# A change to a kernel

A Trainium2 kernel in raw Bass. Each change is traced through the code before it is run; then its result is given, and at the end why.

## The inputs

From the reference program:

~~~python
kernel_name = 'mk_xattn_ffn_d1_seqx_r8_46d296'
~~~

The reference program's inputs, by name, type and shape:

~~~text
x: float32 [4, 256, 128]
ctx_1024: float32 [4, 1601, 128]
L0_xattn_Wq: float32 [128, 128]
L0_xattn_bq: float32 [128]
L0_xattn_Wk: float32 [128, 128]
L0_xattn_bk: float32 [128]
L0_xattn_Wv: float32 [128, 128]
L0_xattn_bv: float32 [128]
L0_ffn_router_weight: float32 [8, 128]
L0_ffn_router_bias: float32 [8]
L0_ffn_gate_up_proj: float32 [8, 128, 512]
L0_ffn_gate_up_bias: float32 [8, 512]
L0_ffn_down_proj: float32 [8, 256, 128]
L0_ffn_down_bias: float32 [8, 128]
~~~

## The kernel

This version passes the check below. Parts that the changes do not touch are left out, as marked.

~~~python
import numpy as np
import concourse.bass as bass
from concourse import mybir
from contextlib import ExitStack
F32 = mybir.dt.float32
F32R = mybir.dt.float32r
ALU = mybir.AluOpType
ACT = mybir.ActivationFunctionType
AX = mybir.AxisListType
BATCHES, QUERIES, DIM = 4, 256, 128
KEYS = 1601
EXPERTS, HIDDEN, TOP_K = 8, 256, 2
P = 128
TILES = BATCHES * QUERIES // P
TPB = QUERIES // P
KT_FULL = KEYS // P
KT = KT_FULL + 1
K_REST = KEYS - KT_FULL * P
KEYS_EVEN = KEYS + KEYS % 2
SCALE = float(1.0 / np.sqrt(DIM).astype(np.float32))
CLIP = 100.0
EPS = 1e-5
ALPHA, LIMIT = 1.702, 7.0
E_BASE = float(np.float32(np.e))
_CW = KEYS // 4 // 2 * 2
SCORE_CHUNKS = [(c * _CW, _CW, _CW) for c in range(3)] + [(3 * _CW, KEYS - 3 * _CW, KEYS_EVEN - 3 * _CW)]
NCH = len(SCORE_CHUNKS)
PREP = [(0, 2), (2, 3), (5, 3)]
CTX_GROUPS = [(t, min(4, KT - t)) for t in range(0, KT, 4)]
PT_GROUPS = [(t, min(2, KT - t)) for t in range(0, KT, 2)]
CTX_FIRST = 4
PAIRS = EXPERTS // 2
WARM_UP = 10
HALF = TILES // 2
HTOK = HALF * P
STEPS = 2 * EXPERTS
PAIR_STEPS = [(0, 0), (1, 0), (0, 1), (1, 1)]
def _transpose_bank_uses():
    order = [("ctx", 0, g) for g in range(len(CTX_GROUPS))]
    for b in range(BATCHES + 1):
        for ctx_part, pt_part in (((0, 1), (0, 1, 2, 3)), ((2, 3), (4, 5, 6))):
            order += [("ctx", b + 1, g) for g in ctx_part if b + 1 < BATCHES]
            order += [("pt", b - 1, g) for g in pt_part if b >= 1]
    seen, found = [0, 0], {}
    for kind, b, g in order:
        found[kind, b, g] = (g % 2, seen[g % 2])
        seen[g % 2] += 1
    return found, seen
T_USE, T_TOTAL = _transpose_bank_uses()
def build(nc, x, ctx_in, att_w, more_w, rows, gu, dn, db, out):
    es = ExitStack()
    with es:
        def sb(name, shape, dt=F32):
            return es.enter_context(nc.sbuf_tensor(name, shape, dt))
        def sem(name):
            return es.enter_context(nc.semaphore(name))
        x_sb = sb("x_sb", [P, TILES, DIM])
        ctx_sb = [sb(f"ctx_sb{b}", [P, KT, DIM]) for b in range(BATCHES)]
        att_sb = sb("att_sb", [P, 2 * DIM + 2])
        wq_sb, wkT_sb, bqk_sb = att_sb[:, 0:DIM], att_sb[:, DIM:2 * DIM], att_sb[:, 2 * DIM:2 * DIM + 2]
        more_sb = sb("more_sb", [P, DIM + EXPERTS + EXPERTS * 4])
        wv_sb, wr_sb, gub_sb = more_sb[:, 0:DIM], more_sb[:, DIM:DIM + EXPERTS], more_sb[:, DIM + EXPERTS:]
        rows_sb = sb("rows_sb", [P, DIM + EXPERTS])
        bv_sb, rb_sb = rows_sb[:, 0:DIM], rows_sb[:, DIM:DIM + EXPERTS]
        bqs_sb = sb("bqs_sb", [P, 1])
        gu_sb = sb("gu_sb", [P, EXPERTS * 2 * HIDDEN])
        gub1_sb = sb("gub1_sb", [P, EXPERTS * 4])
        dn_sb = sb("dn_sb", [P, EXPERTS * 2 * DIM])
        db_sb = sb("db_sb", [EXPERTS, DIM])
        ident = sb("ident", [P, P])
        before = sb("before", [P, EXPERTS, EXPERTS])
# ... lines 72 to 78 left out
        shift = sb("shift", [P, TILES])
        xn = sb("xn", [P, TILES, DIM])
        stats2 = sb("stats2", [P, TILES, 6])
        mv2 = sb("mv2", [P, TILES, 2])
        ve2 = sb("ve2", [P, TILES])
        rstd2 = sb("rstd2", [P, TILES])
        xn2 = sb("xn2", [P, TILES, DIM])
        xT = sb("xT", [P, TILES * P])
        qT = sb("qT", [P, TILES * P])
        g_hi = sb("g_hi", [P, TILES * P], F32R)
        g_lo = sb("g_lo", [P, TILES * P], F32R)
        clip_hi = sb("clip_hi", [P, TILES])
        row_max = sb("row_max", [P, TILES, NCH + 1])
        neg_max = sb("neg_max", [P, TILES])
        row_sum = sb("row_sum", [P, TILES])
        inv_sum = sb("inv_sum", [P, TILES])
        ct_hi = [sb(f"ct_hi{i}", [P, KEYS_EVEN], F32R) for i in range(2)]
        ct_lo = [sb(f"ct_lo{i}", [P, KEYS_EVEN], F32R) for i in range(2)]
        sc = sb("sc", [P, TPB, KEYS_EVEN])
        pr = sb("pr", [P, 2, TPB, KEYS_EVEN])
        pT = sb("pT", [P, KT, TPB * P])
        oT = sb("oT", [P, TPB * P])
        xb = sb("xb", [P, TILES, DIM])
        x1 = sb("x1", [P, TILES, DIM])
        x2_hi = sb("x2_hi", [P, TILES * P], F32R)
        x2_lo = sb("x2_lo", [P, TILES * P], F32R)
# ... lines 105 to 107 left out
        lmax = sb("lmax", [P, TILES])
        ex = sb("ex", [P, TILES, EXPERTS])
        esum = sb("esum", [P, TILES])
        esum_inv = sb("esum_inv", [P, TILES])
        prob = sb("prob", [P, TILES, EXPERTS])
        beats = sb("beats", [P, HALF * EXPERTS, EXPERTS])
        ties = sb("ties", [P, HALF * EXPERTS, EXPERTS])
        rank = sb("rank", [P, TILES, EXPERTS])
        w_route = sb("w_route", [P, TILES, EXPERTS])
        w_scaled = sb("w_scaled", [P, TILES * EXPERTS])
        wT = sb("wT", [EXPERTS, TILES * P])
        w_hi = [sb(f"w_hi{i}", [P, 2 * HIDDEN], F32R) for i in range(2)]
        w_lo = [sb(f"w_lo{i}", [P, 2 * HIDDEN], F32R) for i in range(2)]
        gate = sb("gate", [P, 2, 2, HTOK])
        up = sb("up", [P, 2, 2, HTOK])
        act_t = [old[:].rearrange("p (c t) -> p c t", c=2) for old in (xT, qT)]
        y_sb = xn2[:].rearrange("p (k t) d -> p k (t d)", k=2)
        out_sb = xn
        S = [es.enter_context(nc.psum_tensor(f"S{i}", [P, 512], F32)) for i in range(4)]
        T = [es.enter_context(nc.psum_tensor(f"T{i}", [P, 512], F32)) for i in range(2)]
        O = es.enter_context(nc.psum_tensor("O", [P, 512], F32))
        M = es.enter_context(nc.psum_tensor("M", [P, 512], F32))
        BIAS = (O, M)
        bq_scaled = sem("bq_scaled")
        x0_in, x1_in, att_in, more_in = sem("x0_in"), sem("x1_in"), sem("att_in"), sem("more_in")
        ctx_in_s = [sem(f"ctx_in{b}") for b in range(BATCHES)]
        ctx_first_in = sem("ctx_first_in")
        rows_in, db_in, gu_in, dn_in, out_done = sem("rows_in"), sem("db_in"), sem("gu_in"), sem("dn_in"), sem("out_done")
        const_ready = sem("const_ready")
        pad_ready = sem("pad_ready")
        blank_ready = sem("blank_ready")
        var_ready, rstd_ready, xn_ready = sem("var_ready"), sem("rstd_ready"), sem("xn_ready")
        shift_ready = sem("shift_ready")
        stats2_ready, mv2_ready = sem("stats2_ready"), sem("mv2_ready")
        var2_ready, rstd2_ready, xn2_ready = sem("var2_ready"), sem("rstd2_ready"), sem("xn2_ready")
        xT_done, xT_copied, q_done, q_copied = sem("xT_done"), sem("xT_copied"), sem("q_done"), sem("q_copied")
        g_done, g_hi_ready, g_lo_ready = sem("g_done"), sem("g_hi_ready"), sem("g_lo_ready")
        t_done, t_free = [sem("t_done0"), sem("t_done1")], [sem("t_free0"), sem("t_free1")]
        ct_hi_ready = sem("ct_hi_ready")
        s_done, s_free = sem("s_done"), sem("s_free")
        negmax_ready, clipped, p_ready = sem("negmax_ready"), sem("clipped"), sem("p_ready")
        o_done, oT_copied, v_done, x1_ready = sem("o_done"), sem("oT_copied"), sem("v_done"), sem("x1_ready")
        xb_ready, inv_ready = sem("xb_ready"), sem("inv_ready")
        x2_done, x2_hi_ready, x2_lo_ready = sem("x2_done"), sem("x2_hi_ready"), sem("x2_lo_ready")
        r_done, logit_ready, ldiff_ready, exp_ready = sem("r_done"), sem("logit_ready"), sem("ldiff_ready"), sem("exp_ready")
        lmax_ready, esum_ready, esum_inv_ready = sem("lmax_ready"), sem("esum_ready"), sem("esum_inv_ready")
        prob_ready, beats_ready, route_ready = sem("prob_ready"), sem("beats_ready"), sem("route_ready")
        chain = sem("chain")
        w_ready = sem("w_ready")
        w_hi_ready = sem("w_hi_ready")
        gub1_ready = sem("gub1_ready")
        gu_done, gate_copied, up_copied = sem("gu_done"), sem("gate_copied"), sem("up_copied")
        silu_ready, up_clipped, act_ready = sem("silu_ready"), sem("up_clipped"), sem("act_ready")
        y_done, y_scaled, y_added = sem("y_done"), sem("y_scaled"), sem("y_added")
# ... lines 162 to 164 left out
        block = es.enter_context(nc.Block())
        x_v = x.rearrange("b (t p) d -> p (b t) d", p=P)
        out_v = out.rearrange("b (t p) d -> p (b t) d", p=P)
        SETUP_CONSTS = 6
        @block.sync
        def _(sp):
            sp.dma_start(x_sb[:, 0:TPB], x_v[:, 0:TPB]).then_inc(x0_in, 16)
            sp.dma_start(x_sb[:, TPB:TILES], x_v[:, TPB:TILES]).then_inc(x1_in, 16)
            for b in range(BATCHES):
                full = ctx_in[b, 0:KT_FULL * P, :].rearrange("(p t) d -> p t d", t=KT_FULL)
                if b == 0:
                    sp.dma_start(ctx_sb[b][:, 0:CTX_FIRST, :], full[:, 0:CTX_FIRST, :]).then_inc(ctx_first_in, 16)
                    full = full[:, CTX_FIRST:, :]
                sp.dma_start(ctx_sb[b][:, KT_FULL - full.shape[1]:KT_FULL, :], full).then_inc(ctx_in_s[b], 16)
                sp.dma_start(ctx_sb[b][0:K_REST, KT_FULL, :], ctx_in[b, KT_FULL * P:KEYS, :]).then_inc(ctx_in_s[b], 16)
                if b == 0:
                    sp.dma_start(rows_sb[:], rows.partition_broadcast(P)).then_inc(rows_in, 16)
                    sp.dma_start(more_sb[:], more_w).then_inc(more_in, 16)
            sp.dma_start(gu_sb[:].rearrange("p (e n) -> p e n", e=EXPERTS), gu.rearrange("e h n -> h e n")).then_inc(gu_in, 16)
            sp.dma_start(dn_sb[:].rearrange("p (e c h) -> p e c h", e=EXPERTS, c=2),
                         dn.rearrange("e (c p) h -> p e c h", p=P)).then_inc(dn_in, 16)
            sp.dma_start(db_sb[:], db).then_inc(db_in, 16)
            sp.wait_ge(first_half_ready, 1)
            sp.dma_start(out_v[:, 0:HALF], out_sb[:, 0:HALF]).then_inc(out_done, 16)
            for t in range(HALF, TILES, 2):
                sp.wait_ge(out_ready, t - HALF + 2)
                sp.dma_start(out_v[:, t:t + 2], out_sb[:, t:t + 2]).then_inc(out_done, 16)
            sp.wait_ge(out_done, 48)
        @block.gpsimd
        def _(pool):
            nc.gpsimd.memset(ident[:], 0.0).then_inc(const_ready, 1)
# ... lines 196 to 199 left out
            def inverse_root(dst, src, n, ready, k, then):
                pool.wait_ge(ready, k)
                nc.gpsimd.tensor_tensor(dst, src, minus_half[:, 0:n], ALU.pow).then_inc(then, 1)
            inverse_root(rstd[:, 0:TPB], ve[:, 0:TPB], TPB, var_ready, 1, rstd_ready)
            for j in range(1, len(PREP)):
                t0, n = PREP[j]
                inverse_root(rstd[:, t0:t0 + n], ve[:, t0:t0 + n], n, var_ready, j + 1, rstd_ready)
# ... lines 207 to 214 left out
            pool.wait_ge(rows_in, 16)
            nc.gpsimd.tensor_tensor(xb[:], x_sb[:], bv_sb.unsqueeze(1).to_broadcast([P, TILES, DIM]),
                                    ALU.add).then_inc(xb_ready, 1)
            def router_exponentials(b):
                s = slice(b * TPB, (b + 1) * TPB)
                pool.wait_ge(ldiff_ready, b + 1)
                nc.gpsimd.tensor_tensor(ex[:, s, :], e_base[:].rearrange("p (t e) -> p t e", e=EXPERTS),
                                        logit[:, s, :], ALU.pow).then_inc(exp_ready, 1)
            for b in range(BATCHES):
                s = slice(b * TPB, (b + 1) * TPB)
                inverse_root(rstd2[:, s], ve2[:, s], TPB, var2_ready, b + 1, rstd2_ready)
            for b in range(HALF // TPB, BATCHES):
                router_exponentials(b)
            def add_expert(step, k):
                _, h = PAIR_STEPS[k]
                pool.wait_ge(y_scaled, step + 1)
                acc = x1[:, h * HALF:(h + 1) * HALF, :].rearrange("p t d -> p (t d)")
                if not isinstance(step, int) or step >= 1:
                    pool.wait_ge(y_added, step)
                nc.gpsimd.tensor_tensor(acc, acc, y_sb[:, k % 2, :], ALU.add).then_inc(y_added, 1)
# ... lines 235 to 246 left out
        def _(act):
            act.dma_start(att_sb[:], att_w).then_inc(att_in, 16)
            act.wait_ge(pad_ready, 1)
            nc.scalar.activation(neg_max[:, 0:1], inv_sum[:, 0:1], ACT.Exp)
            def evict_q(j):
                t0, n = PREP[j]
                act.wait_ge(q_done, j + 1)
                act.wait_ge(bq_scaled, 1)
                nc.scalar.activation(qT[:, t0 * P:(t0 + n) * P], M[:, 0:n * P], ACT.Identity, bias=bqs_sb[:],
                                     scale=SCALE).then_inc(q_copied, 1)
            def normalise(j):
                t0, n = PREP[j]
                act.wait_ge(shift_ready, j)
                for t in range(t0, t0 + n):
                    ins = nc.scalar.activation(xn[:, t, :], x_sb[:, t, :], ACT.Identity, bias=shift[:, t:t + 1],
                                               scale=rstd[:, t:t + 1])
                ins.then_inc(xn_ready, 1)
            def copy_xT(j):
                t0, n = PREP[j]
                act.wait_ge(xT_done, j + 1)
                nc.scalar.activation(xT[:, t0 * P:(t0 + n) * P], M[:, 0:n * P], ACT.Copy).then_inc(xT_copied, 1)
            def split_g(j):
                t0, n = PREP[j]
                act.wait_ge(g_done, j + 1)
                nc.scalar.activation(g_hi[:, t0 * P:(t0 + n) * P], M[:, 0:n * P], ACT.Copy).then_inc(g_hi_ready, 1)
            def split_ctx(b, g):
                t0, n = CTX_GROUPS[g]
                bank, before_it = T_USE["ctx", b, g]
                w = min(n * P, KEYS - t0 * P)
                act.wait_ge(t_done[bank], before_it + 1)
                nc.scalar.activation(ct_hi[b % 2][:, t0 * P:t0 * P + w], T[bank][:, 0:w], ACT.Copy).then_inc(ct_hi_ready, 1)
            def exponentials(b, q):
                n = b * TPB + q
                act.wait_ge(clipped, n + 1)
                act.wait_ge(negmax_ready, n + 1)
                nc.scalar.activation(pr[:, b % 2, q, 0:KEYS], sc[:, q, 0:KEYS], ACT.Exp, bias=neg_max[:, n:n + 1],
                                     accum_out=row_sum[:, n:n + 1]).then_inc(p_ready, 1)
            def copy_pT(b, g):
                t0, n = PT_GROUPS[g]
                bank, before_it = T_USE["pt", b, g]
                rows = P if t0 < KT_FULL else K_REST
                act.wait_ge(t_done[bank], before_it + 1)
                nc.scalar.activation(pT[0:rows, t0:t0 + n, :].rearrange("p t q -> p (t q)"), T[bank][0:rows, 0:n * TPB * P],
                                     ACT.Copy).then_inc(t_free[bank], 1)
            def copy_oT(b):
                act.wait_ge(o_done, b + 1)
                nc.scalar.activation(oT[:], O[:, 0:TPB * P], ACT.Copy).then_inc(oT_copied, 1)
            def split_x2(b):
                act.wait_ge(x2_done, b + 1)
                nc.scalar.activation(x2_hi[:, b * QUERIES:(b + 1) * QUERIES], M[:, 0:QUERIES], ACT.Copy).then_inc(x2_hi_ready, 1)
            copy_xT(0)
            split_ctx(0, 0)
# ... lines 299 to 315 left out
            exponentials(0, 1)
            for b in range(1, BATCHES):
                if b + 1 < len(PREP):
                    copy_xT(b + 1)
                for g in range(4):
                    copy_pT(b - 1, g)
                if b + 1 < len(PREP):
                    evict_q(b + 1)
                if b + 1 < BATCHES:
                    split_ctx(b + 1, 2)
                    split_ctx(b + 1, 3)
                if b >= 2:
                    split_x2(b - 2)
                exponentials(b, 0)
                if b + 1 < len(PREP):
                    split_g(b + 1)
                for g in range(4, len(PT_GROUPS)):
                    copy_pT(b - 1, g)
                exponentials(b, 1)
                copy_oT(b - 1)
                if b + 2 < BATCHES:
                    split_ctx(b + 2, 0)
                    split_ctx(b + 2, 1)
            last = BATCHES - 1
            act.wait_ge(ldiff_ready, HALF // TPB)
            nc.scalar.activation(ex[:, 0:HALF, :], logit[:, 0:HALF, :], ACT.Exp).then_inc(exp_ready, 1)
            def ups(step, k, col, ih):
                act.wait_ge(gu_done, step * 4 + 2 * ih + 2)
                if not isinstance(step, int) or step >= 2:
                    act.wait_ge(act_ready, step * 2 - 2)
                nc.scalar.activation(up[:, k % 2, ih, :], S[2 * ih + 1][:], ACT.Identity,
                                     bias=gub1_sb[:, bass.ds(col + 2 + ih, 1)]).then_inc(up_copied, 1)
            def silus(step, k, ih):
                act.wait_ge(gate_copied, step * 2 + ih + 1)
                nc.scalar.activation(gate[:, k % 2, ih, :], gate[:, k % 2, ih, :], ACT.Silu,
                                     scale=ALPHA).then_inc(silu_ready, 1)
            def expert(step, k, col):
                for ih in range(2):
                    ups(step, k, col, ih)
                    silus(step, k, ih)
            def split_w_hi(step, k, e):
                act.wait_ge(gu_done, step * 4 + 4)
                nc.scalar.activation(w_hi[k % 2][:], gu_sb[:, bass.ds(e * (2 * HIDDEN), 2 * HIDDEN)],
                                     ACT.Copy).then_inc(w_hi_ready, 1)
            def copy_wT(h):
                act.wait_ge(wT_done, h + 1)
                nc.scalar.activation(wT[:, h * HTOK:(h + 1) * HTOK], BIAS[h][0:EXPERTS, :], ACT.Copy).then_inc(wT_copied, 1)
            def scale_y(step, k, e):
                _, h = PAIR_STEPS[k]
                act.wait_ge(y_done, step + 1)
                if not isinstance(step, int) or step >= 2:
                    act.wait_ge(y_added, step - 1)
                for t in range(HALF):
                    n = h * HALF + t
                    ins = nc.scalar.activation(y_sb[:, k % 2, t * DIM:(t + 1) * DIM], T[k % 2][:, t * DIM:(t + 1) * DIM],
                                               ACT.Copy, scale=w_scaled[:, bass.ds(e * TILES + n, 1)])
                ins.then_inc(y_scaled, 1)
            for g in range(3):
                copy_pT(last, g)
            act.wait_ge(gub1_ready, 1)
            ups(0, 0, 0, 0)
            copy_pT(last, 3)
# ... lines 378 to 391 left out
            for k in range(4):
                e, h = PAIR_STEPS[k]
                act.wait_ge(route_ready, h + 1)
                scale_y(k, k, e)
                s = k + 2
                e, h = PAIR_STEPS[s % 4]
                expert(s, s % 4, (s // 4 * 2 + e) * 4)
                if h == 1:
                    split_w_hi(s, s, 2 + e)
            with act.Fori(1, PAIRS - 1) as i:
                for k in range(4):
                    scale_y(i * 4 + k, k, i * 2 + PAIR_STEPS[k][0])
# ... lines 404 to 418 left out
        def _(dve):
            links = [0]
            def link(ins):
                links[0] += 1
                ins.then_inc(chain, 1)
                dve.wait_ge(chain, links[0])
            def moments(src, st, m, v, t0, n, then, negated=None):
                for t in range(t0, t0 + n):
                    ins = nc.vector.bn_stats(st[:, t, :], src[:, t, :])
                link(ins)
                for t in range(t0, t0 + n):
                    ins = nc.vector.bn_aggr(m[:, t, :], st[:, t, :])
                link(ins)
                if negated is not None:
                    nc.vector.tensor_scalar(negated[:, t0:t0 + n], m[:, t0:t0 + n, 0], -1.0, None, ALU.mult)
                nc.vector.tensor_scalar(v[:, t0:t0 + n], m[:, t0:t0 + n, 1], EPS, None, ALU.add).then_inc(then, 1)
            def normalise(dst, src, m, r, t0, n, ready, k, then):
                dve.wait_ge(ready, k)
                for t in range(t0, t0 + n):
                    ins = nc.vector.tensor_scalar(dst[:, t, :], src[:, t, :], m[:, t, 0:1], r[:, t:t + 1],
                                                  ALU.subtract, ALU.mult)
                ins.then_inc(then, 1)
            def split_g(j):
                t0, n = PREP[j]
                s = slice(t0 * P, (t0 + n) * P)
                dve.wait_ge(g_hi_ready, j + 1)
                nc.vector.tensor_tensor(g_lo[:, s], M[:, 0:n * P], g_hi[:, s].bitcast(F32), ALU.subtract)
                nc.vector.tensor_scalar(clip_hi[:, t0:t0 + n], M[:, 3 * P:3 * P + n], -1.0, CLIP, ALU.mult, ALU.add)
                nc.vector.tensor_scalar(row_max[:, t0:t0 + n, NCH], M[:, 3 * P:3 * P + n], -1.0, -CLIP,
                                        ALU.mult, ALU.add).then_inc(g_lo_ready, 1)
            def split_ctx(b, g):
                t0, n = CTX_GROUPS[g]
                bank, _ = T_USE["ctx", b, g]
                w = min(n * P, KEYS - t0 * P)
                s = slice(t0 * P, t0 * P + w)
                dve.wait_ge(ct_hi_ready, b * len(CTX_GROUPS) + g + 1)
                nc.vector.tensor_tensor(ct_lo[b % 2][:, s], T[bank][:, 0:w], ct_hi[b % 2][:, s].bitcast(F32),
                                        ALU.subtract).then_inc(t_free[bank], 1)
            def clip_scores(b, q, chunks=range(NCH)):
                n = b * TPB + q
                if chunks[0] == 0:
                    dve.wait_ge(g_lo_ready, prep_of(n) + 1)
                    if b >= 1:
                        dve.wait_ge(p_ready, n - TPB + 1)
                for c in chunks:
                    c0, w, _ = SCORE_CHUNKS[c]
                    dve.wait_ge(s_done, n * NCH + c + 1)
                    nc.vector.tensor_scalar(sc[:, q, c0:c0 + w], S[c][:, 0:w], clip_hi[:, n:n + 1], None, ALU.min, ALU.max,
                                            accum_out=row_max[:, n, c:c + 1]).then_inc(s_free, 1)
            def finish_scores(b, q, between=None):
                n = b * TPB + q
                dve.wait_ge(s_free, (n + 1) * NCH)
                nc.vector.tensor_reduce(neg_max[:, n:n + 1], row_max[:, n, :], AX.X, ALU.max, negate=True).then_inc(negmax_ready, 1)
                if between:
                    between()
                nc.vector.tensor_scalar(sc[:, q, 0:KEYS], sc[:, q, 0:KEYS], row_max[:, n, NCH:NCH + 1], None,
                                        ALU.max).then_inc(clipped, 1)
            def invert_sums(b):
                s = slice(b * TPB, (b + 1) * TPB)
                dve.wait_ge(p_ready, (b + 1) * TPB)
                nc.vector.reciprocal(inv_sum[:, s], row_sum[:, s]).then_inc(inv_ready, 1)
            def residual(b):
                dve.wait_ge(inv_ready, b + 1)
                dve.wait_ge(v_done, b + 1)
                dve.wait_ge(xb_ready, 1)
                for q in range(TPB):
                    n = b * TPB + q
                    ins = nc.vector.scalar_tensor_tensor(x1[:, n, :], O[:, q * DIM:(q + 1) * DIM], inv_sum[:, n:n + 1],
                                                         xb[:, n, :], ALU.mult, ALU.add)
                ins.then_inc(x1_ready, 1)
            def residual_stats(b):
                dve.wait_ge(x1_ready, b + 1)
                for n in range(b * TPB, (b + 1) * TPB):
                    ins = nc.vector.bn_stats(stats2[:, n, :], x1[:, n, :])
                ins.then_inc(stats2_ready, 1)
            def residual_mean(b):
                dve.wait_ge(stats2_ready, b + 1)
                for n in range(b * TPB, (b + 1) * TPB):
                    ins = nc.vector.bn_aggr(mv2[:, n, :], stats2[:, n, :])
                ins.then_inc(mv2_ready, 1)
            def residual_variance(b):
                s = slice(b * TPB, (b + 1) * TPB)
                dve.wait_ge(mv2_ready, b + 1)
                nc.vector.tensor_scalar(ve2[:, s], mv2[:, s, 1], EPS, None, ALU.add).then_inc(var2_ready, 1)
            def residual_moments(b):
                residual_stats(b)
                residual_mean(b)
                residual_variance(b)
            def split_x2(b):
                s = slice(b * QUERIES, (b + 1) * QUERIES)
                dve.wait_ge(x2_hi_ready, b + 1)
                nc.vector.tensor_tensor(x2_lo[:, s], M[:, 0:QUERIES], x2_hi[:, s].bitcast(F32),
                                        ALU.subtract).then_inc(x2_lo_ready, 1)
            def add_router_bias(b):
                s = slice(b * TPB, (b + 1) * TPB)
                dve.wait_ge(r_done, b + 1)
                dve.wait_ge(rows_in, 16)
                nc.vector.tensor_tensor(logit[:, s, :], M[:, 0:TPB * EXPERTS].rearrange("p (t e) -> p t e", e=EXPERTS),
                                        rb_sb.unsqueeze(1).to_broadcast([P, TPB, EXPERTS]), ALU.add).then_inc(logit_ready, 1)
            def logit_maximum(b):
                s = slice(b * TPB, (b + 1) * TPB)
                dve.wait_ge(logit_ready, b + 1)
                nc.vector.tensor_reduce(lmax[:, s], logit[:, s, :], AX.X, ALU.max).then_inc(lmax_ready, 1)
            def logit_differences(b):
                s = slice(b * TPB, (b + 1) * TPB)
                dve.wait_ge(lmax_ready, b + 1)
                nc.vector.tensor_tensor(logit[:, s, :], logit[:, s, :],
                                        lmax[:, s].unsqueeze(2).to_broadcast([P, TPB, EXPERTS]),
                                        ALU.subtract).then_inc(ldiff_ready, 1)
            def half(h):
                return slice(h * HALF, (h + 1) * HALF)
            def sum_exponentials(h):
                s = half(h)
                dve.wait_ge(exp_ready, 1 + 2 * h)
                nc.vector.tensor_reduce(esum[:, s], ex[:, s, :], AX.X, ALU.add).then_inc(esum_ready, 1)
            def invert_exponentials(h):
                s = half(h)
                dve.wait_ge(esum_ready, h + 1)
                nc.vector.reciprocal(esum_inv[:, s], esum[:, s]).then_inc(esum_inv_ready, 1)
            def route_probabilities(h):
                s = half(h)
                dve.wait_ge(esum_inv_ready, h + 1)
                nc.vector.tensor_tensor(prob[:, s, :], ex[:, s, :], esum_inv[:, s].unsqueeze(2).to_broadcast([P, HALF, EXPERTS]),
                                        ALU.mult).then_inc(prob_ready, 1)
            def route_compare(h):
                s = half(h)
                cube = [P, HALF, EXPERTS, EXPERTS]
                b4 = beats[:].rearrange("p (t e) j -> p t e j", e=EXPERTS)
                t4 = ties[:].rearrange("p (t e) j -> p t e j", e=EXPERTS)
                other, own = prob[:, s, :].unsqueeze(2).to_broadcast(cube), prob[:, s, :].unsqueeze(3).to_broadcast(cube)
                dve.wait_ge(const_ready, SETUP_CONSTS)
                dve.wait_ge(prob_ready, h + 1)
                link(nc.vector.tensor_tensor(t4, other, own, ALU.is_equal))
                nc.vector.tensor_tensor(b4, other, own, ALU.is_gt)
                link(nc.vector.tensor_tensor(t4, t4, before[:].unsqueeze(1).to_broadcast(cube), ALU.mult))
                nc.vector.tensor_tensor(beats[:], beats[:], ties[:], ALU.add).then_inc(beats_ready, 1)
            def route_weights(h):
                s = half(h)
                dve.wait_ge(beats_ready, h + 1)
                link(nc.vector.tensor_reduce(rank[:, s, :], beats[:].rearrange("p (t e) j -> p t e j", e=EXPERTS), AX.X, ALU.add))
                link(nc.vector.scalar_tensor_tensor(w_route[:, s, :], rank[:, s, :], float(TOP_K), prob[:, s, :],
                                                    ALU.is_lt, ALU.mult))
                nc.vector.tensor_scalar(w_scaled[:].rearrange("p (e t) -> p t e", t=TILES)[:, s, :], w_route[:, s, :],
                                        1.0 / ALPHA, None, ALU.mult).then_inc(route_ready, 1)
            def split_w_hi(e, buf):
                nc.vector.tensor_copy(w_hi[buf][:], gu_sb[:, bass.ds(e * (2 * HIDDEN), 2 * HIDDEN)]).then_inc(w_hi_ready, 1)
            def split_w_lo(e, buf):
                dve.wait_ge(w_hi_ready, e + 1)
                nc.vector.tensor_tensor(w_lo[buf][:], gu_sb[:, bass.ds(e * (2 * HIDDEN), 2 * HIDDEN)],
                                        w_hi[buf][:].bitcast(F32), ALU.subtract).then_inc(w_ready, 1)
            def prep_of(n):
                return next(j for j, (t0, m) in enumerate(PREP) if t0 <= n < t0 + m)
# ... lines 571 to 640 left out
            def gates(step, k, col, ih):
                dve.wait_ge(gu_done, step * 4 + 2 * ih + 1)
                nc.vector.tensor_scalar(gate[:, k % 2, ih, :], S[2 * ih][:], gub_sb[:, bass.ds(col + ih, 1)], LIMIT,
                                        ALU.add, ALU.min).then_inc(gate_copied, 1)
            def clip_ups(step, k, ih):
                dve.wait_ge(up_copied, step * 2 + ih + 1)
                nc.vector.tensor_scalar(up[:, k % 2, ih, :], up[:, k % 2, ih, :], 1.0 + LIMIT, 1.0 - LIMIT,
                                        ALU.min, ALU.max).then_inc(up_clipped, 1)
            def products(step, k, halves=range(2)):
                for ih in halves:
                    dve.wait_ge(up_clipped, step * 2 + ih + 1)
                    dve.wait_ge(silu_ready, step * 2 + ih + 1)
                    if not isinstance(step, int) or step >= 2:
                        dve.wait_ge(y_done, step - 1)
                    nc.vector.tensor_tensor(act_t[k % 2][:, ih, :], up[:, k % 2, ih, :], gate[:, k % 2, ih, :],
                                            ALU.mult).then_inc(act_ready, 1)
            def expert(step, k, col, split=None):
                for ih in range(2):
                    gates(step, k, col, ih)
                    clip_ups(step, k, ih)
                products(step, k, [0])
                if split is not None:
                    split_w_lo(split, k % 2)
                products(step, k, [1])
# ... lines 665 to 724 left out
            def add_bias(h):
                dve.wait_ge(db_done, h + 1)
                dve.wait_ge(y_added, STEPS - 3)
                s = slice(h * HALF, (h + 1) * HALF)
                nc.vector.tensor_tensor(x1[:, s, :], BIAS[h][:].rearrange("p (t d) -> p t d", d=DIM), x1[:, s, :],
                                        ALU.add).then_inc(bias_added, 1)
            col = i * 8 + 4
# ... lines 732 to 741 left out
            for t in range(HALF):
                n = HALF + t
                w = (EXPERTS - 2) * TILES + n
                nc.vector.scalar_tensor_tensor(x1[:, n, :], T[0][:, t * DIM:(t + 1) * DIM], w_scaled[:, w:w + 1],
                                               x1[:, n, :], ALU.mult, ALU.add).then_inc(y_tile_added, 1)
            for t in range(HALF):
# ... lines 748 to 750 left out
                w = (EXPERTS - 1) * TILES + n
                nc.vector.scalar_tensor_tensor(out_sb[:, n, :], S[t][:, 0:DIM], w_scaled[:, w:w + 1],
                                               x1[:, n, :], ALU.mult, ALU.add).then_inc(out_ready, 1)
        @block.tensor
        def _(pe):
            def three(dst, a_hi, a_lo, b_hi, b_lo):
                nc.tensor.matmul(dst, a_hi, b_hi, start=True, stop=False)
                nc.tensor.matmul(dst, a_hi, b_lo, start=False, stop=False)
                return nc.tensor.matmul(dst, a_lo, b_hi, start=False, stop=True)
            def transpose_xn(j):
                t0, n = PREP[j]
                if j == 0:
                    pe.wait_ge(const_ready, 3)
                else:
                    pe.wait_ge(g_lo_ready, j)
                pe.wait_ge(xn_ready, j + 1)
                for t in range(n):
                    ins = nc.tensor.transpose(M[:, t * P:(t + 1) * P], xn[:, t0 + t, :], ident[:])
                ins.then_inc(xT_done, 1)
            def project_q(j):
                t0, n = PREP[j]
                pe.wait_ge(att_in, 16)
                pe.wait_ge(xT_copied, j + 1)
                nc.tensor.matmul(M[:, 0:n * P], wq_sb, xT[:, t0 * P:(t0 + n) * P], start=True, stop=True).then_inc(q_done, 1)
            def fold_keys(j):
                t0, n = PREP[j]
                pe.wait_ge(q_copied, j + 1)
                nc.tensor.matmul(M[:, 0:n * P], wkT_sb, qT[:, t0 * P:(t0 + n) * P], start=True, stop=True)
                for t in range(n):
                    ins = nc.tensor.matmul(M[:, 3 * P + t:3 * P + t + 1], qT[:, (t0 + t) * P:(t0 + t + 1) * P],
                                           bqk_sb[:, 1:2], start=True, stop=True)
                ins.then_inc(g_done, 1)
            def transpose_ctx(b, g):
                t0, n = CTX_GROUPS[g]
                bank, before_it = T_USE["ctx", b, g]
                if b == 0 and t0 + n <= CTX_FIRST:
                    pe.wait_ge(ctx_first_in, 16)
                else:
                    pe.wait_ge(ctx_in_s[b], 32)
                if before_it:
                    pe.wait_ge(t_free[bank], before_it)
                for t in range(t0, t0 + n):
                    rows = P if t < KT_FULL else K_REST
                    ins = nc.tensor.transpose(T[bank][:, (t - t0) * P:(t - t0) * P + rows], ctx_sb[b][0:rows, t, :],
                                              ident[0:rows, 0:rows])
                ins.then_inc(t_done[bank], 1)
            def scores(b, q, chunks):
                n = b * TPB + q
                tok = slice(n * P, (n + 1) * P)
                if n == 0 and chunks[0] == 0:
                    pe.wait_ge(pad_ready, 1)
                if chunks[0] == 0:
                    pe.wait_ge(g_lo_ready, next(j for j, (t0, m) in enumerate(PREP) if t0 <= n < t0 + m) + 1)
                for c in chunks:
                    c0, _, w = SCORE_CHUNKS[c]
                    if q == 0:
                        bank, before_it = T_USE["ctx", b, (c0 + w - 1) // P // CTX_GROUPS[0][1]]
                        pe.wait_ge(t_free[bank], before_it + 1)
                    if n:
                        pe.wait_ge(s_free, (n - 1) * NCH + c + 1)
                    three(S[c][:, 0:w], g_hi[:, tok], g_lo[:, tok], ct_hi[b % 2][:, c0:c0 + w],
                          ct_lo[b % 2][:, c0:c0 + w]).then_inc(s_done, 1)
            def transpose_p(b, g):
                t0, n = PT_GROUPS[g]
                bank, before_it = T_USE["pt", b, g]
                pe.wait_ge(p_ready, (b + 1) * TPB)
                pe.wait_ge(t_free[bank], before_it)
                for t in range(t0, t0 + n):
                    rows = P if t < KT_FULL else K_REST
                    for q in range(TPB):
                        at = ((t - t0) * TPB + q) * P
                        ins = nc.tensor.transpose(T[bank][0:rows, at:at + P], pr[:, b % 2, q, t * P:t * P + rows], ident[:])
                ins.then_inc(t_done[bank], 1)
            def weighted_sum(b, g):
                t0, n = PT_GROUPS[g]
                bank, before_it = T_USE["pt", b, g]
                pe.wait_ge(t_free[bank], before_it + 1)
                if g == 0 and b:
                    pe.wait_ge(x1_ready, b)
                for t in range(t0, t0 + n):
                    rows = P if t < KT_FULL else K_REST
                    ins = nc.tensor.matmul(O[:, 0:TPB * P], ctx_sb[b][0:rows, t, :], pT[0:rows, t, :],
                                           start=(t == 0), stop=(t == KT - 1))
                if t == KT - 1:
                    ins.then_inc(o_done, 1)
            def project_v(b):
                pe.wait_ge(more_in, 16)
                pe.wait_ge(oT_copied, b + 1)
                for q in range(TPB):
                    ins = nc.tensor.matmul(O[:, q * DIM:(q + 1) * DIM], oT[:, q * P:(q + 1) * P], wv_sb, start=True, stop=True)
                ins.then_inc(v_done, 1)
            def transpose_x2(b):
                pe.wait_ge(xn2_ready, b + 1)
                if b:
                    pe.wait_ge(logit_ready, b)
                for q in range(TPB):
                    ins = nc.tensor.transpose(M[:, q * P:(q + 1) * P], xn2[:, b * TPB + q, :], ident[:])
                ins.then_inc(x2_done, 1)
            def router(b):
                pe.wait_ge(x2_lo_ready, b + 1)
                for q in range(TPB):
                    tok = slice((b * TPB + q) * P, (b * TPB + q + 1) * P)
                    ins = three(M[:, q * EXPERTS:(q + 1) * EXPERTS], x2_hi[:, tok], x2_lo[:, tok], wr_hi[:], wr_lo[:])
                ins.then_inc(r_done, 1)
# ... lines 855 to 864 left out
            def sum_part(b, part):
                for g in range(3) if part == 0 else range(3, len(PT_GROUPS)):
                    if part == 1 and g + 1 < len(PT_GROUPS):
                        transpose_p(b, g + 1)
                    weighted_sum(b, g)
                    if part == 0 and g < 2:
                        transpose_p(b, g + 2)
            scores(0, 0, range(NCH))
            transpose_xn(1)
            transpose_ctx(1, 0)
            transpose_ctx(1, 1)
            project_q(1)
            scores(0, 1, range(NCH))
            transpose_ctx(1, 2)
            transpose_ctx(1, 3)
            fold_keys(1)
            for b in range(1, BATCHES):
                if b + 1 < BATCHES:
                    transpose_ctx(b + 1, 0)
                    transpose_ctx(b + 1, 1)
                scores(b, 0, [0, 1])
                if 2 <= b < BATCHES - 1:
                    project_v(b - 2)
                scores(b, 0, [2])
                if b == BATCHES - 1:
                    project_v(b - 2)
                if b >= 2:
                    transpose_p(b - 1, 0)
                    transpose_p(b - 1, 1)
                scores(b, 0, [3])
                if b + 1 < len(PREP):
                    transpose_xn(b + 1)
                if b == 1:
                    transpose_p(0, 0)
                    transpose_p(0, 1)
                sum_part(b - 1, 0)
                if b + 1 < len(PREP):
                    project_q(b + 1)
                if b + 1 < BATCHES:
# ... lines 904 to 914 left out
            def gate_up(step, k, ih, loads):
# ... lines 916 to 920 left out
                for part in range(2):
                    if isinstance(step, int) and step == 0:
                        if ih == 0 and part == 0:
                            pe.wait_ge(s_free, TILES * NCH)
                    else:
                        pe.wait_ge(up_copied if part else gate_copied, step * 2 + ih - 1)
                    col = slice((part * 2 + ih) * P, (part * 2 + ih + 1) * P)
                    three(S[2 * ih + part][:], w_hi[buf][:, col], w_lo[buf][:, col], x2_hi[:, tok], x2_lo[:, tok]).then_inc(gu_done, 1)
            def down(step, k, e, tiles_apart=False):
# ... lines 930 to 933 left out
                for t in range(HALF):
                    for ih in range(2):
                        if t == 0:
                            pe.wait_ge(act_ready, step * 2 + ih + 1)
                        dst = S[t][:, 0:DIM] if tiles_apart else T[k % 2][:, t * DIM:(t + 1) * DIM]
                        ins = nc.tensor.matmul(dst, act_t[k % 2][:, ih, t * P:(t + 1) * P],
                                               dn_sb[:, bass.ds((e * 2 + ih) * DIM, DIM)], start=(ih == 0), stop=(ih == 1))
                    if tiles_apart:
                        ins.then_inc(y_tile_done, 1)
                if not tiles_apart:
                    ins.then_inc(y_done, 1)
            def transpose_weights(h):
                pe.wait_ge(route_ready, h + 1)
                for t in range(HALF):
                    ins = nc.tensor.transpose(BIAS[h][0:EXPERTS, t * P:(t + 1) * P], w_route[:, h * HALF + t, :], ident[:])
                ins.then_inc(wT_done, 1)
            def routed_bias(h):
                pe.wait_ge(db_in, 16)
                pe.wait_ge(wT_copied, h + 1)
                for t in range(HALF):
                    n = h * HALF + t
                    ins = nc.tensor.matmul(BIAS[h][:, t * DIM:(t + 1) * DIM], wT[:, n * P:(n + 1) * P], db_sb[:],
                                           start=True, stop=True)
                ins.then_inc(db_done, 1)
# ... lines 958 to 968 left out
            gate_up(1, 1, 1, 2)
            pe.wait_ge(x1_ready, BATCHES)
            transpose_weights(0)
            transpose_x2(last)
# ... lines 973 to 987 left out
            i = PAIRS - 1
            pe.wait_ge(logit_ready, BATCHES)
            transpose_weights(1)
            for k in range(4):
                down(i * 4 + k, k, i * 2 + PAIR_STEPS[k][0], tiles_apart=(k == 3))
                s = k + 2
                if s < 4:
                    for ih in range(2):
                        gate_up(i * 4 + s, s, ih, i * 2 + PAIR_STEPS[s][0] + 1)
                if k == 0:
                    routed_bias(1)
def kernel(x, ctx_1024, L0_xattn_Wq, L0_xattn_bq, L0_xattn_Wk, L0_xattn_bk, L0_xattn_Wv, L0_xattn_bv,
           L0_ffn_router_weight, L0_ffn_router_bias, L0_ffn_gate_up_proj, L0_ffn_gate_up_bias,
           L0_ffn_down_proj, L0_ffn_down_bias):
    import concourse.bacc as bacc
    from concourse.bass_utils import run_bass_kernel_spmd
    a = np.ascontiguousarray
    arrays = {
        "in_x": a(x), "in_ctx": a(ctx_1024),
        "in_att_w": a(np.concatenate([L0_xattn_Wq, np.asarray(L0_xattn_Wk).T, np.asarray(L0_xattn_bq)[:, None],
                                      np.asarray(L0_xattn_bk)[:, None]], axis=1)),
        "in_more_w": a(np.concatenate([L0_xattn_Wv, np.asarray(L0_ffn_router_weight).T,
                                       np.asarray(L0_ffn_gate_up_bias).reshape(EXPERTS * 4, P).T], axis=1)),
        "in_rows": a(np.concatenate([L0_xattn_bv, L0_ffn_router_bias])),
        "in_gu": a(L0_ffn_gate_up_proj), "in_dn": a(L0_ffn_down_proj), "in_db": a(L0_ffn_down_bias),
    }
    nc = bacc.Bacc("TRN2", target_bir_lowering=False, num_devices=1)
    args = [nc.dram_tensor(n, v.shape, mybir.dt.from_np(v.dtype), kind="ExternalInput").ap() for n, v in arrays.items()]
    out = nc.dram_tensor("out_x", (BATCHES, QUERIES, DIM), F32, kind="ExternalOutput").ap()
    build(nc, *args, out)
    r = run_bass_kernel_spmd(nc, [arrays], core_ids=[0])
    return r.results[0]["out_x"]
~~~

## The check

Each version is built for the chip and then run in the instruction-level simulator with its race detector on. The run must end, and the outputs must be finite and agree with the reference within bounds. A version can fail by a data race, a semaphore race, a deadlock, NaN or inf, wrong values, a read of memory that it has not written, or a refusal by the build. The simulator fills memory that was never written with NaN and refuses most reads of bytes that still belong to an earlier tile.

## Change 1, to the kernel above

~~~diff
--- before.py
+++ after.py
@@ -29,6 +29,7 @@
 CTX_GROUPS = [(t, min(4, KT - t)) for t in range(0, KT, 4)]
 PT_GROUPS = [(t, min(2, KT - t)) for t in range(0, KT, 2)]
 CTX_FIRST = 4
+KEYS_LOADED = (2, 3)
 PAIRS = EXPERTS // 2
 WARM_UP = 10
 HALF = TILES // 2
@@ -39,7 +40,7 @@
     order = [("ctx", 0, g) for g in range(len(CTX_GROUPS))]
     for b in range(BATCHES + 1):
         for ctx_part, pt_part in (((0, 1), (0, 1, 2, 3)), ((2, 3), (4, 5, 6))):
-            order += [("ctx", b + 1, g) for g in ctx_part if b + 1 < BATCHES]
+            order += [("ctx", b + 1, g) for g in ctx_part if b + 1 < BATCHES and b + 1 not in KEYS_LOADED]
             order += [("pt", b - 1, g) for g in pt_part if b >= 1]
     seen, found = [0, 0], {}
     for kind, b, g in order:
@@ -47,7 +48,7 @@
         seen[g % 2] += 1
     return found, seen
 T_USE, T_TOTAL = _transpose_bank_uses()
-def build(nc, x, ctx_in, att_w, more_w, rows, gu, dn, db, out):
+def build(nc, x, ctx_in, ctxT_in, att_w, more_w, rows, gu, dn, db, out):
     es = ExitStack()
     with es:
         def sb(name, shape, dt=F32):
@@ -120,6 +121,7 @@
         w_lo = [sb(f"w_lo{i}", [P, 2 * HIDDEN], F32R) for i in range(2)]
         gate = sb("gate", [P, 2, 2, HTOK])
         up = sb("up", [P, 2, 2, HTOK])
+        keysT = {b: old[:].rearrange("p k c t -> p (k c t)")[:, 0:KEYS_EVEN] for b, old in zip(KEYS_LOADED, (gate, up))}
         act_t = [old[:].rearrange("p (c t) -> p c t", c=2) for old in (xT, qT)]
         y_sb = xn2[:].rearrange("p (k t) d -> p k (t d)", k=2)
         out_sb = xn
@@ -132,6 +134,7 @@
         x0_in, x1_in, att_in, more_in = sem("x0_in"), sem("x1_in"), sem("att_in"), sem("more_in")
         ctx_in_s = [sem(f"ctx_in{b}") for b in range(BATCHES)]
         ctx_first_in = sem("ctx_first_in")
+        keysT_in = {b: sem(f"keysT_in{b}") for b in KEYS_LOADED}
         rows_in, db_in, gu_in, dn_in, out_done = sem("rows_in"), sem("db_in"), sem("gu_in"), sem("dn_in"), sem("out_done")
         const_ready = sem("const_ready")
         pad_ready = sem("pad_ready")
@@ -143,7 +146,7 @@
         xT_done, xT_copied, q_done, q_copied = sem("xT_done"), sem("xT_copied"), sem("q_done"), sem("q_copied")
         g_done, g_hi_ready, g_lo_ready = sem("g_done"), sem("g_hi_ready"), sem("g_lo_ready")
         t_done, t_free = [sem("t_done0"), sem("t_done1")], [sem("t_free0"), sem("t_free1")]
-        ct_hi_ready = sem("ct_hi_ready")
+        ct_hi_ready, keys_lo_ready = sem("ct_hi_ready"), sem("keys_lo_ready")
         s_done, s_free = sem("s_done"), sem("s_free")
         negmax_ready, clipped, p_ready = sem("negmax_ready"), sem("clipped"), sem("p_ready")
         o_done, oT_copied, v_done, x1_ready = sem("o_done"), sem("oT_copied"), sem("v_done"), sem("x1_ready")
@@ -177,6 +180,8 @@
                     full = full[:, CTX_FIRST:, :]
                 sp.dma_start(ctx_sb[b][:, KT_FULL - full.shape[1]:KT_FULL, :], full).then_inc(ctx_in_s[b], 16)
                 sp.dma_start(ctx_sb[b][0:K_REST, KT_FULL, :], ctx_in[b, KT_FULL * P:KEYS, :]).then_inc(ctx_in_s[b], 16)
+                if b + 1 in KEYS_LOADED:
+                    sp.dma_start(keysT[b + 1], ctxT_in[b + 1]).then_inc(keysT_in[b + 1], 16)
                 if b == 0:
                     sp.dma_start(rows_sb[:], rows.partition_broadcast(P)).then_inc(rows_in, 16)
                     sp.dma_start(more_sb[:], more_w).then_inc(more_in, 16)
@@ -271,10 +276,20 @@
                 nc.scalar.activation(g_hi[:, t0 * P:(t0 + n) * P], M[:, 0:n * P], ACT.Copy).then_inc(g_hi_ready, 1)
             def split_ctx(b, g):
                 t0, n = CTX_GROUPS[g]
+                if b in KEYS_LOADED:
+                    return split_keysT(b, g)
                 bank, before_it = T_USE["ctx", b, g]
                 w = min(n * P, KEYS - t0 * P)
                 act.wait_ge(t_done[bank], before_it + 1)
                 nc.scalar.activation(ct_hi[b % 2][:, t0 * P:t0 * P + w], T[bank][:, 0:w], ACT.Copy).then_inc(ct_hi_ready, 1)
+            def split_keysT(b, g):
+                t0, n = CTX_GROUPS[g]
+                w = min(n * P, KEYS - t0 * P)
+                if g == 0:
+                    act.wait_ge(keysT_in[b], 16)
+                    act.wait_ge(s_done, (b - 1) * TPB * NCH)
+                nc.scalar.activation(ct_hi[b % 2][:, t0 * P:t0 * P + w], keysT[b][:, t0 * P:t0 * P + w],
+                                     ACT.Copy).then_inc(ct_hi_ready, 1)
             def exponentials(b, q):
                 n = b * TPB + q
                 act.wait_ge(clipped, n + 1)
@@ -448,10 +463,14 @@
                                         ALU.mult, ALU.add).then_inc(g_lo_ready, 1)
             def split_ctx(b, g):
                 t0, n = CTX_GROUPS[g]
-                bank, _ = T_USE["ctx", b, g]
                 w = min(n * P, KEYS - t0 * P)
                 s = slice(t0 * P, t0 * P + w)
                 dve.wait_ge(ct_hi_ready, b * len(CTX_GROUPS) + g + 1)
+                if b in KEYS_LOADED:
+                    nc.vector.tensor_tensor(ct_lo[b % 2][:, s], keysT[b][:, s], ct_hi[b % 2][:, s].bitcast(F32),
+                                            ALU.subtract).then_inc(keys_lo_ready, 1)
+                    return
+                bank, _ = T_USE["ctx", b, g]
                 nc.vector.tensor_tensor(ct_lo[b % 2][:, s], T[bank][:, 0:w], ct_hi[b % 2][:, s].bitcast(F32),
                                         ALU.subtract).then_inc(t_free[bank], 1)
             def clip_scores(b, q, chunks=range(NCH)):
@@ -781,6 +800,8 @@
                                            bqk_sb[:, 1:2], start=True, stop=True)
                 ins.then_inc(g_done, 1)
             def transpose_ctx(b, g):
+                if b in KEYS_LOADED:
+                    return
                 t0, n = CTX_GROUPS[g]
                 bank, before_it = T_USE["ctx", b, g]
                 if b == 0 and t0 + n <= CTX_FIRST:
@@ -803,7 +824,10 @@
                     pe.wait_ge(g_lo_ready, next(j for j, (t0, m) in enumerate(PREP) if t0 <= n < t0 + m) + 1)
                 for c in chunks:
                     c0, _, w = SCORE_CHUNKS[c]
-                    if q == 0:
+                    if q == 0 and b in KEYS_LOADED:
+                        pe.wait_ge(keys_lo_ready, KEYS_LOADED.index(b) * len(CTX_GROUPS)
+                                   + (c0 + w - 1) // P // CTX_GROUPS[0][1] + 1)
+                    elif q == 0:
                         bank, before_it = T_USE["ctx", b, (c0 + w - 1) // P // CTX_GROUPS[0][1]]
                         pe.wait_ge(t_free[bank], before_it + 1)
                     if n:
@@ -1002,8 +1026,13 @@
     import concourse.bacc as bacc
     from concourse.bass_utils import run_bass_kernel_spmd
     a = np.ascontiguousarray
+    ctx = np.asarray(ctx_1024)
+    ctxT = np.zeros((BATCHES, DIM, KEYS_EVEN), np.float32)
+    ctxT[:, :, 0:KT_FULL * P] = (ctx[:, 0:KT_FULL * P].reshape(BATCHES, P, KT_FULL, DIM)
+                                 .transpose(0, 3, 2, 1).reshape(BATCHES, DIM, KT_FULL * P))
+    ctxT[:, :, KT_FULL * P:KEYS] = ctx[:, KT_FULL * P:].transpose(0, 2, 1)
     arrays = {
-        "in_x": a(x), "in_ctx": a(ctx_1024),
+        "in_x": a(x), "in_ctx": a(ctx_1024), "in_ctxT": ctxT,
         "in_att_w": a(np.concatenate([L0_xattn_Wq, np.asarray(L0_xattn_Wk).T, np.asarray(L0_xattn_bq)[:, None],
                                       np.asarray(L0_xattn_bk)[:, None]], axis=1)),
         "in_more_w": a(np.concatenate([L0_xattn_Wv, np.asarray(L0_ffn_router_weight).T,
~~~

### Trace

1. The hunks in order.
 - `KEYS_LOADED = (2, 3)` is a new constant.
 - The bank table drops ctx uses of batches 2 and 3, which alters `T_USE` and `T_TOTAL` (banks T0, T1; `t_done`, `t_free`).
 - `build` gains `ctxT_in` as its third tensor.
 - `keysT` views `gate` (batch 2) and `up` (batch 3), columns 0:1602 of 2048.
 - New semaphores: `keysT_in2`, `keysT_in3`, `keys_lo_ready`.
 - SP loads `keysT[b + 1]` after `ctx_sb[b]`, for b = 1 and 2.
 - ACT `split_ctx` diverts to `split_keysT`, which writes `ct_hi[b % 2]`.
 - DVE `split_ctx` reads `keysT` and increments `keys_lo_ready` in place of `t_free`.
 - PE `transpose_ctx` returns at once for batches 2 and 3.
 - PE `scores` waits on `keys_lo_ready` for those batches.
 - The host builds `ctxT` with shape (4, 128, 1602).

2. Host layout and shapes. KEYS is 1601, KT_FULL 12, KT 13, K_REST 65, KEYS_EVEN 1602. The device loads `ctx_in[b, 0:KT_FULL * P, :].rearrange("(p t) d -> p t d", t=KT_FULL)`, so tile t, partition p is row 12p + t, and its transpose puts that row in column 128t + p. The host reshapes to [b, p, t, d] and transposes to [b, d, t, p], giving column 128t + p. The tail is rows 1536 to 1600 in columns 1536 to 1600. These agree. `arrays` is ordered x, ctx, ctxT, att_w, as `build` takes them. Source `ctxT_in[b + 1]` is [128, 1602] fp32 and the destination view is [128, 1602] fp32; the DMA does not cast.

3. Do `gate` and `up` have another owner while they hold keys? In the printed lines the first writer of `gate` is DVE `gates(0, ...)`, behind `gu_done`, and of `up` is ACT `ups(0, 0, 0, 0)`, also behind `gu_done`. PE's step 0 `gate_up` waits `pe.wait_ge(s_free, TILES * NCH)`, that is 32. Those 32 clips follow every score, and the scores follow `keys_lo_ready` 8, which follows the last ACT and DVE read of `keysT`. The write-after-read is ordered. The DMA into them waits for nothing, and no printed line touches the two tensors earlier. Left-out setup lines cannot be checked.

4. Is the overwrite of `ct_hi[0]` by batch 2 ordered after batch 0's scores? Previously the wait on `t_done` gave this, since PE transposed (2, 0) after `scores(0, 1)`. Now `act.wait_ge(s_done, (b - 1) * TPB * NCH)` asks for 8 at b = 2 and 16 at b = 3. Each batch makes 2 × 4 = 8 increments, one on the last matmul of `three`. The Trainium skill's TensorE page states that matmuls start and end in program order, so 8 means all of batch 0 is finished and 16 all of batch 1. Groups 1 to 3 follow group 0 on ACT's FIFO. DVE writes `ct_lo` only after `ct_hi_ready`, hence after the same wait. Closed.

5. Can that wait deadlock? The old wait needed `transpose_ctx(2, 0)`, issued at the head of loop b = 1, after `scores(0, 1, ...)`. For batch 3 it needed the head of loop b = 2, after `scores(1, 1)`. The new targets are met earlier in PE's program, so ACT at the same place waits for less. `keysT_in` comes from SP loads with no wait in front of them. There is no new cycle.

6. Counts. DVE waits `ct_hi_ready` at `b * 4 + g + 1`; ACT still makes four increments per batch, 16 in all. For `scores`, the last columns of the chunks are 399, 799, 1199 and 1601, in tiles 3, 6, 9 and 12, hence groups 0, 1, 2 and 3. Batch 2 waits 1, 2, 3, 4 and batch 3 waits 5, 6, 7, 8. Only DVE increments `keys_lo_ready`, in that order. Column 1601 of `ct_hi` and `ct_lo` is untouched by the split (w = 65 at group 3), just as with the old split.

7. Bank table. ctx 0 and ctx 1 give each T bank uses 0 to 3. The first P transpose, pt (0, 0), now has `before_it` 4 on bank 0, and pt (0, 1) has 4 on bank 1. The four increments on each come from DVE's splits of batches 0 and 1. pt (0, 2) then waits 5, supplied by `copy_pT(0, 0)`. Later batches have only pt uses, in PE's issue order. `T_USE` is never indexed for ctx 2 or 3, because the early returns, and in `scores` the `if` branch, precede the lookup. This agrees.

8. Operand rules. ACT reads fp32 SBUF and writes F32R SBUF. DVE reads two SBUF inputs, both from partition 0, so they share a quadrant. No SBUF or PSUM tensor is added, so space there does not grow.

9. The removed block on PE. The early return in `transpose_ctx` takes away the transposes and `pe.wait_ge(t_free[bank], before_it)`, and also `pe.wait_ge(ctx_in_s[b], 32)`. Does anything still read `ctx_sb[2]` and `ctx_sb[3]`? Yes: `weighted_sum` uses `ctx_sb[b][0:rows, t, :]` as the stationary operand for every b. Its waits are `t_free[bank]` and, at g = 0, `x1_ready` at b. `transpose_p` waits `p_ready` and `t_free`. None names `ctx_in_s`, and `ctx_in_s` is waited on in no other printed place.

10. Does another chain order the loads? Take batch 2. SP issues `ctx_sb[2]` (two DMAs, `ctx_in_s[2]`), then `keysT[3]`, then `ctx_sb[3]`. `weighted_sum(2, 0)` runs in loop b = 3, after scores of batch 3, so it follows `keysT_in3` at 16. That is another DMA's semaphore. The Trainium skill's DMA page says completion is not FIFO per issuing engine, and that only the full 16 means all data landed. So `keysT_in3` at 16 is not the full count of `ctx_sb[2]`'s own DMAs.

11. Batch 3 is weaker still: `ctx_sb[3]` is issued after `keysT[3]`, so not even issue order puts it before anything that `keysT_in3` releases. Later loads on the same queue (`gu_in`, `dn_in`) would be other semaphores again. The call of `sum_part` for the last batch is left out, but `weighted_sum` itself is printed and holds no wait on the load. The DMA writes of `ctx_sb[2]` and `ctx_sb[3]` therefore have no edge to PE's reads through their own semaphores.

12. Would it show as NaN instead? The loads are issued near the start and the reads come late, after three batches of scores, so the bytes have probably landed and the values would be right. The missing wait on `ctx_in_s` remains on every schedule, and a race detector goes by ordering. Batches 0 and 1 keep their waits.

13. Weighing: layout, counts, bank table and buffer reuse hold. The one fault is the load-completion wait that vanished with the transposes, likely first met where `weighted_sum(2, 0)` reads `ctx_sb[2]` on PE against SP's DMA write. A left-out PE line waiting on `ctx_in_s` would save it, but the old code had no need of one. The forecast is a data race.

Verdict before the run: it fails with a data race (chance of passing: 8 in 100).

### Result

The version failed with a semaphore race.

~~~text
SemaphoreRace: The program ends on core 0 but no engine of the core is ordered after these semaphore increments. Wait for each on core 0 before the program ends (a plain Pool drain also waits for Pool's own DMAs):
  semaphore $107 ctx_in2: SP (I-63) (incremented it to 32)
  semaphore $108 ctx_in3: SP (I-66) (incremented it to 32)
~~~

## Trying a fix

Step 9 found it: the early return drops PE's only printed wait on `ctx_in_s[2]` and `ctx_in_s[3]`. Those are the message's $107 `ctx_in2` and $108 `ctx_in3`, whose second SP loads, I-63 and I-66, raise them to 32 unobserved.

~~~diff
--- before.py
+++ after.py
@@ -852,4 +852,6 @@
                 if g == 0 and b:
                     pe.wait_ge(x1_ready, b)
+                    if b in KEYS_LOADED:
+                        pe.wait_ge(ctx_in_s[b], 32)
                 for t in range(t0, t0 + n):
                     rows = P if t < KT_FULL else K_REST
~~~

PE now waits for both loads of `ctx_sb[2]` and `ctx_sb[3]` (16 + 16 = 32) before the first matmul that reads them, so the wait on the loads' own full counts and the end-of-program order return together. Later groups follow on PE's queue. SP issues these loads behind no wait, so no deadlock arises, and no count or space changes. The remaining risk is another fault in left-out lines, such as an early use of `gate` or `up`; a pass is likely. Chance of passing: 90 in 100.

The patched version passed the check.

The run confirms that the two increments are now observed and that no second fault shows in the check; the patched version was not run on a chip. The patch cures the fault: PE now waits for both loads ahead of its first printed read of each tile. It gives up no part of the change. By the same reasoning the wait before the early `return` in `transpose_ctx` would also serve; that form was not run.

## Why change 1 failed

The deciding rule comes from the message: at the program's end some engine of the core must be ordered after each DMA's increment. SP's last wait, on `out_done`, gives no such order. Before the change, PE's wait in `transpose_ctx` protected the later reads too. On a chip (not run) the loads start early, but no wait on their own full counts shows that they landed.

The trace in hindsight. Steps 9 to 11 reached the lost wait. Step 13 went wrong: "The forecast is a data race." It assumed, without checking, that this would be the reported class.

Step 9 had already noted that `ctx_in_s` "is waited on in no other printed place". The printed check lists "a semaphore race" as a failure separate from "a data race". Following `.then_inc(ctx_in_s[b], 16)` for b = 2 and 3 to the end, past `sp.wait_ge(out_done, 48)`, would have shown increments that no printed line observes.

Step 12's sentence that "a race detector goes by ordering" does not settle which report comes out, and why no data race was reported first is not shown. The counts in steps 4, 6 and 7 hold on recounting.

To carry over. When a change removes a consumer that held the only wait on a DMA's semaphore, while the DMA stays, check both that every remaining reader is ordered after the load has landed, by its own wait or through another engine's, and that some engine of the core is ordered after the increments before the program ends, even where no reader remains.
